# A four-layer graph network with attention, message passing and layer normalization

A Trainium2 kernel in raw Bass, and a series of changes to it. Each change is traced through the code, then its result is given.

The kernel handles the input graphs in groups of G = 2 and pipelines two groups: `group(i, j)` runs the first layer of group i (`front`) beside the later three layers of group j = i - 1 (`back`). Each compute engine traces group(0, None), group(1, 0), a loop over the middle groups and group(None, ITERS - 1), while the sync engine loads inputs and stores `xout`. The tensor engine does transposes and matmuls into eight named PSUM banks, the scalar engine copies out high parts, the vector engine takes low parts and statistics, and gpsimd builds masks and normalizes. Buffers such as `mvb`, `rsb` and `ysb` exist once and serve several layers of every group. After set-up, order between engines comes from semaphores whose thresholds grow with the group index, and `Steps` gives vector and gpsimd a completion wait between dependent instructions of their own.

## The inputs

The reference program's inputs, by name, type and shape:

~~~text
x: float32 [64, 128, 256]
adj: float32 [64, 128, 128]
nodemask: bool [64, 128]
L0_gnn_W_qkv: float32 [256, 1536]
L0_gnn_W_out: float32 [512, 256]
L0_gnn_b_out: float32 [256]
L1_gnn_W1: float32 [512, 256]
L1_gnn_b1: float32 [512]
L1_gnn_gamma: float32 [512]
L1_gnn_beta: float32 [512]
L1_gnn_W2: float32 [256, 512]
L1_gnn_b2: float32 [256]
L2_gnn_Wv: float32 [256, 256]
L2_gnn_bv: float32 [256]
L2_gnn_aw: float32 [512, 1]
L2_gnn_ab: float32 [1]
L2_gnn_Wk: float32 [3, 256, 256]
L2_gnn_bk: float32 [3, 256]
L3_gnn_W: float32 [256, 512]
~~~

## The kernel

This version passes the check below. Parts that the changes do not touch are left out, as marked.

~~~python
from contextlib import ExitStack
import concourse.bass as bass
from concourse import mybir
F32 = mybir.dt.float32
F32R = mybir.dt.float32r
BF16 = mybir.dt.bfloat16
U8 = mybir.dt.uint8
ALU = mybir.AluOpType
ACT = mybir.ActivationFunctionType
AX_X = mybir.AxisListType.X
AX_XY = mybir.AxisListType.XY
P = 128
HEADS = 8
DH = 64
MIX = 0.33
LN_EPS = 1e-5
DEG_EPS = 1e-6
DEN_EPS = 1e-12
TINY = 1.2e-38
SLOPE = 0.2
BIG = float(2.0 ** 100)
def gnn_stack_kernel(nc, x, adj, nodemask, W_qkv, W_out, b_out, W1, b1, gamma, beta, W2, b2,
                     Wv, bv, aw, ab, Wk, bk, W3, out):
    NG, N, D = x.shape
    G = 2
    ITERS = NG // G
    DC = D // P
    INNER = HEADS * DH
    IC = INNER // P
    DHID = W1.shape[0]
    HC = DHID // P
    QKB = 2 * INNER // P
    SCALE = float(DH) ** -0.5
    VX = DH + 1
    assert N == P and D == 256 and DHID == 512 and INNER == 512 and QKB == 8
    ctx = ExitStack()
    with ctx:
        free = nc.sbuf_bytes_remaining - 64
        arena = ctx.enter_context(nc.sbuf_tensor("arena", [P, free // 4], F32))
# ... lines 40 to 50 left out
        def pair(name, shape):
            return at(name + "_hi", shape, F32R), at(name + "_lo", shape, F32R)
# ... lines 53 to 86 left out
        HT = at("HT", [P, G, P])
        BHT = at("BHT", [P, G, P])
        DHn = at("DHn", [P, G, P])
        DHT = at("DHT", [P, G, P])
        AT = at("AT", [P, G, P])
# ... lines 92 to 168 left out
        PS = ctx.enter_context(nc.psum_tensor("PS", [P, 8, 512], F32))
        bA, bB, bD, bC, bE, bP, bQ, bR = range(8)
        def sem(name):
            return ctx.enter_context(nc.semaphore(name))
# ... lines 173 to 180 left out
        set_wji = sem("set_wji")
        set_pe = sem("set_pe")
        set_copy = sem("set_copy")
        set_hi = sem("set_hi")
# ... lines 185 to 191 left out
        (dve_xT0, dve_HT, dve_wone, dve_m33, dve_Be, dve_Dn, dve_DH, dve_vo, dve_sub, dve_O, dve_OT, dve_y0, dve_mv0,
         dve_deg) = (sem("dve_" + n) for n in ("xT0", "HT", "wone", "m33", "Be", "Dn", "DH", "vo", "sub", "O", "OT", "y0",
                                                "mv0", "deg"))
        (pool_mrow, pool_mbc, pool_resid0, pool_BHT, pool_gate, pool_gT, pool_x1, pool_adjTb) = (
            sem("pool_" + n) for n in ("mrow", "mbc", "resid0", "BHT", "gate", "gT", "x1", "adjTb"))
        (pe_ax, pe_h, pe_hT, pe_y1, pe_xT2, pe_Z01, pe_Z2, pe_si, pe_T1, pe_T2, pe_xT3, pe_Z3, pe_T3) = (
            sem("pe_" + n) for n in ("ax", "h", "hT", "y1", "xT2", "Z01", "Z2", "si", "T1", "T2", "xT3", "Z3", "T3"))
        (act_ax, act_relu, act_hT, act_xT2, act_Z1, act_Z2, act_E, act_Y, act_xT3, act_za, act_zb) = (
            sem("act_" + n) for n in ("ax", "relu", "hT", "xT2", "Z1", "Z2", "E", "Y", "xT3", "za", "zb"))
        (dve_ax, dve_hb, dve_mvh, dve_hT, dve_mv1, dve_xT2, dve_Z0, dve_Z2, dve_sj, dve_al, dve_Y, dve_Yl, dve_o2,
         dve_mv2, dve_xT3, dve_zb, dve_o3, dve_mv3) = (
            sem("dve_" + n) for n in ("ax", "hb", "mvh", "hT", "mv1", "xT2", "Z0", "Z2", "sj", "al", "Y", "Yl", "o2",
                                      "mv2", "xT3", "zb", "o3", "mv3"))
        (pool_u, pool_resid1, pool_hn, pool_x2, pool_x3, pool_aT, pool_out) = (
            sem("pool_" + n) for n in ("u", "resid1", "hn", "x2", "x3", "aT", "out"))
        dve_fstep, dve_bstep, pool_fstep, pool_bstep = (
            sem(n) for n in ("dve_fstep", "dve_bstep", "pool_fstep", "pool_bstep"))
        DVE_FSTEPS, DVE_BSTEPS, POOL_FSTEPS, POOL_BSTEPS = 7 + 3 * G, 2 + 13 * G, 3 + 2 * G, 1 + 10 * G
        class Steps:
            def __init__(self, eng, signal, i, per_group):
                self.eng, self.signal, self.i, self.per_group, self.n = eng, signal, i, per_group, 0
            def done(self, ins):
                self.n += 1
                ins.then_inc(self.signal, 1)
                self.eng.wait_ge(self.signal, self.i * self.per_group + self.n)
        raw = wqkv_raw
        splits = []
        for c in range(DC):
            splits.append((raw[:, c, :, 0:2, :].rearrange("p h t d -> p t h d"), wqk[0][:, c], wqk[1][:, c], None,
                           (ld_wqkv, 16)))
        for c in range(DC):
            splits.append((raw[:, c, :, 2, :], wvo[0][:, c, 0:INNER].rearrange("p (h d) -> p h d", h=HEADS),
                           wvo[1][:, c, 0:INNER].rearrange("p (h d) -> p h d", h=HEADS), None, (ld_wqkv, 16)))
        splits.append((wout_raw[:], wout[0][:], wout[1][:], None, (ld_wout, 16)))
        for k in range(2):
            splits.append((wk_raw[:, k], wk01[0][:, :, k, :], wk01[1][:, :, k, :], None, (ld_wk, 48)))
        splits.append((wk_raw[:, 2], wk2[0][:, :, 0:D], wk2[1][:, :, 0:D], None, (ld_wk, 48)))
        splits.append((wji[:, 0, :], wk2[0][:, :, D], wk2[1][:, :, D], None, (set_wji, 1)))
        for c in range(DC):
            splits.append((wji[:, 1, c:c + 1].to_broadcast([P, P]), wi[0][:, c, :], wi[1][:, c, :], None,
                           (set_wji, 1)))
        SET_WVT, SET_W2T, SET_W1, SET_W3, SET_WVO, SET_BW, SET_MASK = 1, 2, 3, 4, 5, 6, 7
        for c in range(DC):
            splits.append((PS[:, 2 + c, :], w1t[0][:, c], w1t[1][:, c], None, (set_pe, SET_W1)))
        for c in range(DC):
            splits.append((PS[:, 4 + c, :].rearrange("p (t o) -> p t o", t=2), w3t[0][:, c], w3t[1][:, c], None,
                           (set_pe, SET_W3)))
        splits.append((PS[:, bQ, :].rearrange("p (c d) -> p c d", c=DC), wvo[0][:, :, INNER:], wvo[1][:, :, INNER:],
                       None, (set_pe, SET_WVO)))
        for k in range(HC):
            splits.append((w2T_raw[:, k], w2t[0][:, k], w2t[1][:, k], gamma_c[:, k:k + 1], (set_copy, 2)))
        N_SPLITS = len(splits)
        N_COPIES = 4
        N_SMALL = 3
        xg = x.rearrange("g n d -> n g d")
        ag = adj.rearrange("g n m -> n g m")
        og = out.rearrange("g n d -> n g d")
        mask_rows = nodemask.rearrange("(i g) n -> i (g n)", g=G)
        def set_up_done(eng):
            eng.wait_ge(set_hi, N_SPLITS)
            eng.wait_ge(set_lo, N_SPLITS)
            eng.wait_ge(set_copy, N_COPIES)
            eng.wait_ge(set_small, N_SMALL)
            eng.wait_ge(pool_const, 16)
        dve_past, pool_past = sem("dve_past"), sem("pool_past")
        def settle(eng):
            eng.sem_inc(dve_past if eng is nc.vector else pool_past, 1)
        block = ctx.enter_context(nc.Block())
        @block.sync
        def _(sp):
            sp.dma_start(wqkv_raw[:].rearrange("p c h t d -> p c (h t d)"),
                         W_qkv.rearrange("(c p) n -> p c n", p=P)).then_inc(ld_wqkv, 16)
            sp.dma_start(w2_raw[:], W2.rearrange("(c p) n -> p c n", p=P)).then_inc(ld_w2, 16)
            sp.dma_start(w1_raw[:], W1.rearrange("(c p) n -> p c n", p=P)).then_inc(ld_w1, 16)
            sp.dma_start(wout_raw[:], W_out.rearrange("(c p) n -> p c n", p=P)).then_inc(ld_wout, 16)
            sp.dma_start(w3_raw[:], W3.rearrange("(c p) n -> p c n", p=P)).then_inc(ld_w3, 16)
# ... lines 268 to 274 left out
            load_group(0)
            with sp.Fori(0, ITERS - 1) as i:
                sp.wait_ge(pe_adjT, i + 1)
                sp.wait_ge(pe_xT0, i + 1)
# ... lines 279 to 281 left out
                sp.wait_ge(pool_mbc, i + 1)
                sp.wait_ge(pool_mrow, i * 4 + 4)
                load_group(i + 1)
                sp.wait_ge(pool_out, i * G + G)
                sp.dma_start(og[:, bass.ds(i * G, G), :], xout[:]).then_inc(y_out, 16)
            sp.wait_ge(pool_out, ITERS * G)
            sp.dma_start(og[:, (ITERS - 1) * G:, :], xout[:]).then_inc(y_out, 16)
            sp.wait_ge(y_out, 16 * ITERS)
        @block.tensor
        def _(pe):
            def mm3(dst, lhs, rhs, start=True, stop=True):
                pe.matmul(dst, lhs[0], rhs[0], start=start, stop=False)
                pe.matmul(dst, lhs[0], rhs[1], start=False, stop=False)
                return pe.matmul(dst, lhs[1], rhs[0], start=False, stop=stop)
            def both(t, *index):
                return t[0][index], t[1][index]
            A = slice(None)
            def set_up():
                pe.wait_ge(ident_ok, 2)
                pe.wait_ge(set_flat, 1)
                for k in range(IC):
                    for c in range(DC):
                        last = pe.transpose(PS[:, bA + k // 2, (k % 2) * D + c * P:(k % 2) * D + (c + 1) * P],
                                            wv_flat[:, c, k * P:(k + 1) * P], ident[:])
                last.then_inc(set_pe, 1)
                pe.wait_ge(ld_w2, 16)
                for k in range(HC):
                    for c in range(DC):
                        last = pe.transpose(PS[:, bQ + k // 2, (k % 2) * D + c * P:(k % 2) * D + (c + 1) * P],
                                            w2_raw[:, c, k * P:(k + 1) * P], ident[:])
                last.then_inc(set_pe, 1)
                pe.wait_ge(ld_w1, 16)
                for c in range(DC):
                    for k in range(HC):
                        last = pe.transpose(PS[:, 2 + c, k * P:(k + 1) * P], w1_raw[:, k, c * P:(c + 1) * P], ident[:])
                last.then_inc(set_pe, 1)
                pe.wait_ge(ld_w3, 16)
                for c in range(DC):
                    for t in range(2):
                        for o in range(DC):
                            last = pe.transpose(PS[:, 4 + c, t * D + o * P:t * D + (o + 1) * P],
                                                w3_raw[:, o, t * D + c * P:t * D + (c + 1) * P], ident[:])
                last.then_inc(set_pe, 1)
                pe.wait_ge(set_copy, 2)
                pe.wait_ge(ld_wout, 16)
                for c in range(DC):
                    for k in range(IC):
                        last = pe.matmul(PS[:, bQ, c * D:(c + 1) * D], wvT[:, k, c * P:(c + 1) * P], wout_raw[:, k, :],
                                         start=(k == 0), stop=(k == IC - 1))
                last.then_inc(set_pe, 1)
                pe.wait_ge(set_beta, 1)
                for k in range(HC):
                    last = pe.matmul(PS[:, bR, 0:D], beta_bc[:, k, :], w2T_raw[:, k, :],
                                     start=(k == 0), stop=(k == HC - 1))
                last.then_inc(set_pe, 1)
                pe.wait_ge(set_maskf, 1)
                pe.transpose(PS[:, bA, 0:NG], maskf[:], ident[0:NG, 0:NG]).then_inc(set_pe, 1)
            def adjT_(i):
                pe.wait_ge(a_in, i * 16 + 16)
                for g in range(G):
                    last = pe.transpose(PS[:, bA, g * P:(g + 1) * P], adj_in[:, g, :], ident[:])
                last.then_inc(pe_adjT, 1)
            def xT0_(i):
                pe.wait_ge(x_in, i * 16 + 16)
                pe.wait_ge(dve_y0, i * G)
                for c in range(DC):
                    for g in range(G):
                        last = pe.transpose(PS[:, bB, (c * G + g) * P:(c * G + g + 1) * P],
                                            xin[:, g, c * P:(c + 1) * P], ident[:])
                last.then_inc(pe_xT0, 1)
            def qk_(i, k):
                bank = (bC, bD, bE, bC)[k]
                if k == 0:
                    pe.wait_ge(act_xT0, i + 1)
# ... lines 356 to 372 left out
            def v_(i, g):
                if g == 0:
                    pe.wait_ge(act_qk, i * 4 + 2)
                else:
                    pe.wait_ge(act_qk, i * 4 + 4)
                bv_, bo_ = ((bB, bD), (bE, bC))[g]
                for c in range(DC):
                    last = mm3(PS[:, bv_, :], both(xT0, A, c, g), both(wvo, A, c, slice(0, INNER)),
                               start=(c == 0), stop=(c == DC - 1))
                last.then_inc(pe_v, 1)
                for c in range(DC):
                    last = mm3(PS[:, bo_, 0:D], both(xT0, A, c, g), both(wvo, A, c, slice(INNER, INNER + D)),
                               start=(c == 0), stop=(c == DC - 1))
                last.then_inc(pe_vo, 1)
# ... lines 387 to 397 left out
            def S_(i, t):
                if t == 0:
                    pe.wait_ge(pool_mrow, i * 4 + 4)
                pe.wait_ge(act_v, i * G + t + 1)
                pe.wait_ge(act_vo, i * G + t + 1)
# ... lines 403 to 450 left out
            def ax_(j, g):
                if g == 1:
                    pe.wait_ge(dve_o3, j * G)
                pe.wait_ge(pool_x1, j * G + g + 1)
                pe.wait_ge(act_AT, j + 1)
                for c in range(DC):
# ... lines 457 to 466 left out
            def hT_(j, g):
                pe.wait_ge(pool_hn, j * G + g + 1)
                for k in range(HC):
                    last = pe.matmul(PS[:, (bQ, bR)[g], k * P:(k + 1) * P], hid[:, g, k * P:(k + 1) * P], AT[:, g, :],
                                     start=True, stop=True)
                last.then_inc(pe_hT, 1)
# ... lines 473 to 527 left out
            def T3_(j, g):
# ... lines 529 to 531 left out
                pe.wait_ge(dve_zb, j * G + g + 1)
                mm3(PS[:, (bQ, bE)[g], 0:D], both(aT, A, g), both(zb, A, g)).then_inc(pe_T3, 1)
            def group(i, j):
                F, B = i is not None, j is not None
# ... lines 536 to 592 left out
                if B:
                    xT_(j, x3, pool_x3, pe_xT3)
                if F:
                    W_(i, 1)
                if B:
                    Z3_(j, 0)
                    Z3_(j, 1)
                    T3_(j, 0)
                    T3_(j, 1)
            set_up()
            set_up_done(pe)
            group(0, None)
            group(1, 0)
            with pe.Fori(1, ITERS - 1) as j:
                group(j + 1, j)
            group(None, ITERS - 1)
        @block.scalar
        def _(act):
            act.dma_start(wv2_raw[:], Wv.rearrange("(c p) n -> p c n", p=P)).then_inc(ld_vec, 16)
            act.dma_start(aw_bc[:], aw.rearrange("(t n) a -> t (n a)", t=2).partition_broadcast(P)).then_inc(ld_vec, 16)
            act.dma_start(bv_bc[:], bv.partition_broadcast(P)).then_inc(ld_vec, 16)
            act.dma_start(ab_bc[:], ab.partition_broadcast(P)).then_inc(ld_vec, 16)
            act.dma_start(bk_raw[:], bk.partition_broadcast(P)).then_inc(ld_vec, 16)
            act.dma_start(bout_bc[:], b_out.partition_broadcast(P)).then_inc(ld_vec, 16)
            act.dma_start(b1_bc[:], b1.partition_broadcast(P)).then_inc(ld_vec, 16)
            act.dma_start(b2_bc[:], b2.partition_broadcast(P)).then_inc(ld_vec, 16)
# ... lines 619 to 622 left out
            def set_up():
                def move(dst, src, n):
                    act.wait_ge(set_pe, n)
                    act.activation(dst, src, copy).then_inc(set_copy, 1)
                act.wait_ge(ld_gb, 32)
                move(wvT[:].rearrange("p (b k) d -> p b (k d)", b=2), PS[:, bA:bA + 2, :], SET_WVT)
                move(w2T_raw[:].rearrange("p (b k) d -> p b (k d)", b=2), PS[:, bQ:bQ + 2, :], SET_W2T)
                for n, (src, hi, lo, factor, (ready, value)) in enumerate(splits):
                    act.wait_ge(ready, value)
                    if factor is None:
                        act.activation(hi, src, copy).then_inc(set_hi, 1)
                    else:
                        act.activation(hi, src, copy, scale=factor).then_inc(set_hi, 1)
                move(bw_bc[:], PS[:, bR, 0:D], SET_BW)
                move(mask33[:], PS[:, bA, 0:NG], SET_MASK)
            def adjT_(i):
                act.wait_ge(pe_adjT, i + 1)
                act.wait_ge(pool_adjTb, i)
                act.activation(adjT[:].rearrange("p g n -> p (g n)"), PS[:, bA, 0:G * P], copy).then_inc(act_adjT, 1)
            def xT0_(i):
                act.wait_ge(pe_xT0, i + 1)
                act.activation(xT0[0][:].rearrange("p c g n -> p (c g n)"), PS[:, bB, :], copy).then_inc(act_xT0, 1)
            def gate_(i):
                act.wait_ge(act_adjT, i + 1)
                act.wait_ge(pool_gT, i)
                act.activation(gate[:], adjT[:], ACT.Exp, scale=-1.0).then_inc(act_gate, 1)
            def qk_(i, k):
                act.wait_ge(pe_qk, i * 4 + k + 1)
                act.activation(qk[:, 2 * k:2 * k + 2].rearrange("p m g n -> p (m g n)"),
                               PS[:, (bC, bD, bE, bC)[k], :], copy).then_inc(act_qk, 1)
            def v_(i, g):
                bv_, bo_ = ((bB, bD), (bE, bC))[g]
                act.wait_ge(pe_v, i * G + g + 1)
                act.activation(vext[:, g, :, 0:DH], PS[:, bv_, :].rearrange("p (h d) -> p h d", h=HEADS), copy)\
# ... lines 657 to 660 left out
            def DHT_(i):
                act.wait_ge(pe_DHT, i + 1)
                act.activation(DHT[:].rearrange("p g n -> p (g n)"), PS[:, bA, 0:G * P], copy).then_inc(act_DHT, 1)
            def AT_(i):
                act.wait_ge(pe_AT, i + 1)
                act.activation(AT[:].rearrange("p g n -> p (g n)"), PS[:, bA, 0:G * P], copy).then_inc(act_AT, 1)
            def exp_(i, t):
                act.wait_ge(dve_sub, i * G + t + 1)
                act.activation(prob[:, t], prob[:, t], ACT.Exp, scale=SCALE).then_inc(act_exp, 1)
            def PT_(i, t):
                act.wait_ge(pe_PT, i * G + t + 1)
                act.activation(probT[:].rearrange("p (b k) n -> p b (k n)", b=2), PS[:, bB:bD + 1, :], copy)\
                    .then_inc(act_PT, 1)
            def OT_(i, t):
                act.wait_ge(pe_OT, i * G + t + 1)
                act.activation(oT[0][:].rearrange("p k n -> p (k n)"), PS[:, bQ, :], copy).then_inc(act_OT, 1)
            def ax_(j, g):
                act.wait_ge(pe_ax, j * G + g + 1)
                act.activation(axT[0][:, g].rearrange("p c n -> p (c n)"), PS[:, (bP, bQ)[g], 0:D], copy)\
                    .then_inc(act_ax, 1)
            def relu_(j, g):
                act.wait_ge(dve_hb, j * G + g + 1)
                act.activation(hid[:, g], hid[:, g], ACT.Relu).then_inc(act_relu, 1)
            def hT_(j, g):
                act.wait_ge(pe_hT, j * G + g + 1)
                act.activation(hT[0][:, g].rearrange("p k n -> p (k n)"), PS[:, (bQ, bR)[g], :], copy)\
                    .then_inc(act_hT, 1)
            def xT_(j, pe_done, done):
                act.wait_ge(pe_done, j + 1)
                act.activation(xT2[0][:].rearrange("p c g n -> p (c g n)"), PS[:, bR, :], copy).then_inc(done, 1)
            def Z_(j, g):
                act.wait_ge(pe_Z01, j * G + g + 1)
                act.activation(z1[:, g], PS[:, (bP, bR)[g], D:2 * D], copy).then_inc(act_Z1, 1)
                act.wait_ge(pe_Z2, j * G + g + 1)
                act.activation(z2[0][:, g, 0:D], PS[:, (bQ, bA)[g], 0:D], copy).then_inc(act_Z2, 1)
            def E_(j, g):
                act.wait_ge(pe_si, j + 1)
# ... lines 698 to 701 left out
            def Y_(j, g):
                act.wait_ge(dve_Y, j * G + g + 1)
                act.activation(yT[0][:, g], yv[:, g], copy).then_inc(act_Y, 1)
# ... lines 705 to 708 left out
            def group(i, j):
                F, B = i is not None, j is not None
                if F:
                    adjT_(i)
                    xT0_(i)
                if B:
                    ax_(j, 0)
                    ax_(j, 1)
                if F:
                    qk_(i, 0)
                    qk_(i, 1)
                    gate_(i)
                if B:
                    relu_(j, 0)
                if F:
                    qk_(i, 2)
                if B:
                    relu_(j, 1)
                if F:
                    qk_(i, 3)
                    v_(i, 0)
                if B:
                    hT_(j, 0)
                if F:
                    DHT_(i)
                if B:
                    hT_(j, 1)
                if F:
                    v_(i, 1)
                    AT_(i)
                if B:
                    xT_(j, pe_xT2, act_xT2)
                if F:
                    exp_(i, 0)
                if B:
                    Z_(j, 0)
                if F:
                    PT_(i, 0)
                    exp_(i, 1)
                if B:
                    Z_(j, 1)
                    E_(j, 0)
                    E_(j, 1)
                if F:
                    PT_(i, 1)
                    OT_(i, 0)
                if B:
                    Y_(j, 0)
                    Y_(j, 1)
                if F:
                    OT_(i, 1)
                if B:
                    xT_(j, pe_xT3, act_xT3)
                    Z3_(j, 0)
                    Z3_(j, 1)
            set_up()
            set_up_done(act)
            group(0, None)
            group(1, 0)
            with act.Fori(1, ITERS - 1) as j:
                group(j + 1, j)
            group(None, ITERS - 1)
        @block.vector
        def _(dve):
            def f32(t):
                return t.bitcast(F32)
            def set_up():
                dve.wait_ge(ld_wqkv, 16)
                dve.tensor_copy(wv_flat[:].rearrange("p c (h d) -> p c h d", h=HEADS), wqkv_raw[:, :, :, 2, :])\
                    .then_inc(set_flat, 1)
                dve.wait_ge(ld_mask, 16)
                dve.tensor_scalar(maskf[:], mask8[:], MIX, None, ALU.mult).then_inc(set_maskf, 1)
                dve.wait_ge(ld_gb, 32)
                dve.tensor_copy(beta_bc[:], beta_c[:].unsqueeze(2).to_broadcast([P, HC, P])).then_inc(set_beta, 1)
                dve.wait_ge(ld_vec, 16 * 8)
                for t in range(2):
                    dve.tensor_tensor(prod[:, t], wv2_raw[:], aw_bc[:, t:t + 1, :].to_broadcast([P, DC, D]), ALU.mult)\
                        .then_inc(set_prod, 1)
                dve.wait_ge(set_prod, 2)
                dve.tensor_reduce(wji[:], prod[:], AX_X, ALU.add).then_inc(set_wji, 1)
                dve.tensor_tensor(bprod[:], aw_bc[:], bv_bc[:].unsqueeze(1).to_broadcast([P, 2, D]), ALU.mult)\
                    .then_inc(set_prod, 1)
                dve.wait_ge(set_prod, 3)
                dve.tensor_reduce(bsum[:], bprod[:], AX_XY, ALU.add).then_inc(set_small, 1)
                dve.wait_ge(set_small, 1)
                dve.tensor_tensor(gate_c[:], bsum[:], ab_bc[:], ALU.add).then_inc(set_small, 1)
                dve.tensor_reduce(bk_bc[:], bk_raw[:].rearrange("p k d -> p d k"), AX_X, ALU.add).then_inc(set_small, 1)
                for n, (src, hi, lo, factor, (ready, value)) in enumerate(splits):
                    dve.wait_ge(set_hi, n + 1)
                    dve.wait_ge(ready, value)
                    if factor is None:
                        dve.tensor_tensor(lo, src, f32(hi), ALU.subtract).then_inc(set_lo, 1)
                    else:
                        dve.scalar_tensor_tensor(lo, src, factor, f32(hi), ALU.mult, ALU.subtract).then_inc(set_lo, 1)
            def low_part(lo, src, hi, hi_ready, value, done):
                dve.wait_ge(hi_ready, value)
                dve.tensor_tensor(lo, src, f32(hi), ALU.subtract).then_inc(done, 1)
            def stats(step, src, st, mv, done):
                step.done(dve.bn_stats(st, src))
                settle(dve)
                dve.bn_aggr(mv, st).then_inc(done, 1)
            def front(i):
                step = Steps(dve, dve_fstep, i, DVE_FSTEPS)
                def xT0_():
                    low_part(xT0[1][:].rearrange("p c g n -> p (c g n)"), PS[:, bB, :],
                             xT0[0][:].rearrange("p c g n -> p (c g n)"), act_xT0, i + 1, dve_xT0)
# ... lines 815 to 838 left out
                def vo_(g):
                    dve.wait_ge(act_vo, i * G + g + 1)
                    dve.scalar_tensor_tensor(vo[1][:, g], PS[:, (bD, bC)[g], 0:D], m33[:, g:g + 1], f32(vo[0][:, g]),
                                             ALU.mult, ALU.subtract).then_inc(dve_vo, 1)
                def scores(t):
                    dve.wait_ge(pe_S, i * G + t + 1)
                    return (PS[:, bB:bD + 1, :], PS[:, bC:bE + 1, :])[t].rearrange("p b (h n) -> p b h n", n=P)
                def max_(t):
                    s = scores(t)
                    step.done(dve.tensor_reduce(m8[:, t].rearrange("p (b h) -> p b h", b=2), s, AX_X, ALU.max))
# ... lines 849 to 853 left out
                def O_(t):
                    dve.wait_ge(pe_PV, i * G + t + 1)
                    o = PS[:, bC:bE + 1, 0:HEADS // 2 * VX].rearrange("p b (h d) -> p b h d", d=VX)
                    step.done(dve.reciprocal(rl[:, t], o[:, :, :, DH]))
                    dve.tensor_tensor(osb[:].rearrange("p (b h) d -> p b h d", b=2), o[:, :, :, 0:DH],
                                      rl[:, t].unsqueeze(3).to_broadcast([P, 2, HEADS // 2, DH]), ALU.mult)\
                        .then_inc(dve_O, 1)
                def OT_(t):
                    low_part(oT[1][:].rearrange("p k n -> p (k n)"), PS[:, bQ, :],
                             oT[0][:].rearrange("p k n -> p (k n)"), act_OT, i * G + t + 1, dve_OT)
                def y0_(t):
# ... lines 865 to 868 left out
                    stats(step, ys0[:, t], st0[:, t], mv0[:, t], dve_mv0)
                return step, xT0_, incidence, Dn_, vo_, max_, sub_, O_, OT_, y0_
            def back(j):
                step = Steps(dve, dve_bstep, j, DVE_BSTEPS)
                def ax_(g):
                    low_part(axT[1][:, g].rearrange("p c n -> p (c n)"), PS[:, (bP, bQ)[g], 0:D],
                             axT[0][:, g].rearrange("p c n -> p (c n)"), act_ax, j * G + g + 1, dve_ax)
                def hb_(g):
                    dve.wait_ge(pe_h, j * G + g + 1)
                    dve.tensor_tensor(hid[:, g], PS[:, (bR, bP)[g], :], b1_bc[:], ALU.add).then_inc(dve_hb, 1)
                def hstats_(g):
                    dve.wait_ge(act_relu, j * G + g + 1)
                    dve.wait_ge(pool_out, j * G)
                    stats(step, hid[:, g], stb[:, g], mvb[:, g], dve_mvh)
                def hT_(g):
                    low_part(hT[1][:, g].rearrange("p k n -> p (k n)"), PS[:, (bQ, bR)[g], :],
                             hT[0][:, g].rearrange("p k n -> p (k n)"), act_hT, j * G + g + 1, dve_hT)
                def y1_(g):
                    dve.wait_ge(pe_y1, j * G + g + 1)
                    dve.wait_ge(pool_resid1, j * G + g + 1)
                    step.done(dve.tensor_tensor(ysb[:, g], PS[:, (bP, bQ)[g], 0:D], resid[:, g], ALU.add))
                    stats(step, ysb[:, g], stb[:, g], mvb[:, g], dve_mv1)
                def xT_(hi_ready, done):
                    low_part(xT2[1][:].rearrange("p c g n -> p (c g n)"), PS[:, bR, :],
                             xT2[0][:].rearrange("p c g n -> p (c g n)"), hi_ready, j + 1, done)
                def Z_(g):
                    dve.wait_ge(act_Z1, j * G + g + 1)
                    dve.tensor_tensor(z0[:, g], PS[:, (bP, bR)[g], 0:D], bk_bc[:], ALU.add).then_inc(dve_Z0, 1)
                    low_part(z2[1][:, g, 0:D], PS[:, (bQ, bA)[g], 0:D], z2[0][:, g, 0:D], act_Z2, j * G + g + 1,
                             dve_Z2)
                    s = PS[:, (bQ, bA)[g], D:D + 1]
                    step.done(dve.tensor_tensor(sj[:, g, 0:1], s, gate_c[:], ALU.add))
                    dve.tensor_scalar(sj[:, g, 1:2], sj[:, g, 0:1], SLOPE, None, ALU.mult).then_inc(dve_sj, 1)
# ... lines 902 to 916 left out
                def Yl_(g):
                    low_part(yT[1][:, g], yv[:, g], yT[0][:, g], act_Y, j * G + g + 1, dve_Yl)
# ... lines 919 to 925 left out
                def deg_():
                    step.done(dve.tensor_scalar(degb[:], degf[:], DEG_EPS, None, ALU.max))
                    step.done(dve.reciprocal(degb[:], degb[:]))
                def zb_(g):
                    dve.wait_ge(act_za, j * G + g + 1)
                    low_part(zb[1][:, g], PS[:, (bP, bA)[g], D:2 * D], zb[0][:, g], act_zb, j * G + g + 1, dve_zb)
                def o3_(g):
                    dve.wait_ge(pe_T3, j * G + g + 1)
                    dve.scalar_tensor_tensor(ysb[:, g], PS[:, (bQ, bE)[g], 0:D], degb[:, g:g + 1], za[:, g],
                                             ALU.mult, ALU.add).then_inc(dve_o3, 1)
                    dve.wait_ge(dve_o3, j * G + g + 1)
# ... lines 937 to 939 left out
            def group(i, j):
                F, B = i is not None, j is not None
# ... lines 942 to 1006 left out
                if B:
                    zb_(0)
                    zb_(1)
                    o3_(0)
                    o3_(1)
                if F:
                    assert fstep.n == DVE_FSTEPS, fstep.n
                if B:
                    assert bstep.n == DVE_BSTEPS, bstep.n
            set_up()
            set_up_done(dve)
            group(0, None)
            group(1, 0)
            with dve.Fori(1, ITERS - 1) as j:
                group(j + 1, j)
            group(None, ITERS - 1)
        @block.gpsimd
        def _(pool):
            def set_up():
                pool.memset(ident[:], 0.0).then_inc(ident_ok, 1)
                pool.wait_ge(ident_ok, 1)
                pool.affine_select(out=ident[:], in_=ident[:], compare_op=ALU.not_equal, fill=1.0, base=0,
                                   pattern=[[-1, P]], channel_multiplier=1).then_inc(ident_ok, 1)
                pool.memset(vext[:, :, :, DH:VX], 1.0 / MIX).then_inc(pool_const, 1)
                pool.memset(z2[0][:, :, D:D + 2].bitcast(F32), 1.0).then_inc(pool_const, 1)
                pool.memset(z2[1][:, :, D:D + 2].bitcast(F32), 0.0).then_inc(pool_const, 1)
                pool.memset(wone[:, :, 1:2], 1.0).then_inc(pool_const, 1)
                pool.memset(wk2[0][:, :, D + 1:D + 2].bitcast(F32), 0.0).then_inc(pool_const, 1)
                pool.memset(wk2[1][:, :, D + 1:D + 2].bitcast(F32), 0.0).then_inc(pool_const, 1)
                pool.memset(mhalf[:], -0.5).then_inc(pool_const, 1)
                pool.memset(eps_c[:], LN_EPS).then_inc(pool_const, 1)
                pool.memset(mrow_l[:], 0.0).then_inc(pool_const, 1)
                pool.memset(mrow_r[:], 0.0).then_inc(pool_const, 1)
                for col, first, second in ((0, BIG, 1.0), (1, -BIG, 0.0), (2, 0.0, BIG), (3, 1.0, -BIG)):
                    pool.memset(mask_ab[:, col:col + 1], second).then_inc(pool_const, 1)
                for base in (0, DH):
                    pool.wait_ge(pool_const, 14)
                    for col, first in enumerate((BIG, -BIG, 0.0, 1.0)):
                        last = pool.memset(mask_ab[base:base + 1, col:col + 1], first)
                    last.then_inc(pool_const, 1)
            def norm(step, j, mv, rs, src, dst, done):
                step.done(pool.tensor_tensor(rs[:, 0:1], mv[:, 1:2], eps_c[:], ALU.add))
                step.done(pool.tensor_tensor(rs[:, 1:2], rs[:, 0:1], mhalf[:], ALU.pow))
                settle(pool)
                pool.tensor_scalar(dst, src, mv[:, 0:1], rs[:, 1:2], ALU.subtract, ALU.mult).then_inc(done, 1)
            def front(i):
                step = Steps(pool, pool_fstep, i, POOL_FSTEPS)
                def mask_(j):
                    pool.wait_ge(m_in, i * 16 + 16)
                    pool.wait_ge(pe_S, i * G)
                    pool.wait_ge(pool_x1, i * G)
                    if j is not None:
                        pool.wait_ge(pool_out, j * G)
                    settle(pool)
                    for base in (0, DH):
                        rows = mask_bc8[base:base + 2, :]
                        for dst, a in ((mrow_l, 0), (mrow_r, 2)):
                            pool.tensor_scalar(dst[base:base + 2].rearrange("p g n -> p (g n)"), rows,
                                               mask_ab[base:base + 2, a:a + 1], mask_ab[base:base + 2, a + 1:a + 2],
                                               ALU.mult, ALU.add).then_inc(pool_mrow, 1)
                    pool.wait_ge(pool_mrow, i * 4 + 4)
                    settle(pool)
                    pool.tensor_copy(mbc[:], mask_bc8[:]).then_inc(pool_mbc, 1)
                def operator():
                    pool.wait_ge(dve_Be, i + 1)
                    settle(pool)
                    for g in range(G):
                        pool.tensor_scalar(BHT[:, g], HT[:, g], Be[:, g:g + 1], None, ALU.mult)\
                            .then_inc(pool_BHT, 1)
                def resid_():
                    pool.wait_ge(x_in, i * 16 + 16)
                    pool.tensor_tensor(ys0[:], xin[:], bout_bc[:].unsqueeze(1).to_broadcast([P, G, D]), ALU.add)\
                        .then_inc(pool_resid0, 1)
                def gate_():
                    pool.wait_ge(act_gate, i + 1)
                    pool.wait_ge(pool_mbc, i + 1)
                    flat = gate[:].rearrange("p g n -> p (g n)")
                    step.done(pool.tensor_tensor(gate[:], gate[:], adjT[:], ALU.add))
                    step.done(pool.tensor_tensor(flat, flat, mbc[:], ALU.mult))
                    settle(pool)
                    step.done(pool.tensor_copy(gT[0][:], gate[:]))
                    pool.tensor_tensor(gT[1][:], gate[:], gT[0][:].bitcast(F32), ALU.subtract).then_inc(pool_gT, 1)
                def x1_(t):
                    pool.wait_ge(dve_mv0, i * G + t + 1)
                    norm(step, i, mv0[:, t], rs0[:, t], ys0[:, t], x1[:, t], pool_x1)
                def carry():
                    pool.wait_ge(dve_al, i * G)
                    settle(pool)
                    pool.tensor_copy(adjTb[:], adjT[:]).then_inc(pool_adjTb, 1)
                return step, mask_, operator, resid_, gate_, x1_, carry
            def back(j):
                step = Steps(pool, pool_bstep, j, POOL_BSTEPS)
                def resid_(g):
                    pool.wait_ge(dve_Dn, j + 1)
                    settle(pool)
                    pool.tensor_scalar(resid[:, g], bw_bc[:], rA[:, g:g + 1], None, ALU.mult).then_inc(pool_u, 1)
                    pool.wait_ge(pool_u, j * G + g + 1)
                    step.done(pool.tensor_tensor(resid[:, g], resid[:, g], b2_bc[:], ALU.add))
                    pool.wait_ge(pool_x1, j * G + g + 1)
                    step.done(pool.tensor_tensor(resid[:, g], resid[:, g], x1[:, g], ALU.add))
                    pool.tensor_tensor(resid[:, g], resid[:, g], x1[:, g], ALU.add).then_inc(pool_resid1, 1)
                def hn_(g):
                    pool.wait_ge(dve_mvh, j * G + g + 1)
                    norm(step, j, mvb[:, g], rsb[:, g], hid[:, g], hid[:, g], pool_hn)
                def x2_(g):
                    pool.wait_ge(dve_mv1, j * G + g + 1)
                    norm(step, j, mvb[:, g], rsb[:, g], ysb[:, g], x2[:, g], pool_x2)
                def x3_(g):
                    pool.wait_ge(dve_mv2, j * G + g + 1)
                    norm(step, j, mvb[:, g], rsb[:, g], ysb[:, g], x3[:, g], pool_x3)
                def out_(g):
                    pool.wait_ge(dve_mv3, j * G + g + 1)
                    if g == 0:
                        pool.wait_ge(y_out, j * 16)
                    norm(step, j, mvb[:, g], rsb[:, g], ysb[:, g], xout[:, g], pool_out)
                def aT_():
                    pool.wait_ge(pe_T3, j * G)
                    settle(pool)
                    step.done(pool.tensor_copy(aT[0][:], adjTb[:]))
                    pool.tensor_tensor(aT[1][:], adjTb[:], aT[0][:].bitcast(F32), ALU.subtract).then_inc(pool_aT, 1)
                return step, resid_, hn_, x2_, x3_, out_, aT_
            def group(i, j):
                F, B = i is not None, j is not None
                if F:
                    fstep, mask_, operator, fresid_, gate_, x1_, carry = front(i)
                if B:
                    bstep, resid_, hn_, x2_, x3_, out_, aT_ = back(j)
                if F:
                    mask_(j)
                if B:
                    resid_(0)
                    resid_(1)
                    hn_(0)
                    hn_(1)
                if F:
                    operator()
                    fresid_()
                if B:
                    x2_(0)
                    x2_(1)
                if F:
                    gate_()
                if B:
                    aT_()
                    x3_(0)
                    x3_(1)
                if F:
                    if B:
                        pool.wait_ge(pool_aT, j + 1)
                    carry()
                    x1_(0)
                    x1_(1)
                if B:
                    out_(0)
                    out_(1)
                if F:
                    assert fstep.n == POOL_FSTEPS, fstep.n
                if B:
                    assert bstep.n == POOL_BSTEPS, bstep.n
            set_up()
            set_up_done(pool)
            group(0, None)
            group(1, 0)
            with pool.Fori(1, ITERS - 1) as j:
                group(j + 1, j)
            group(None, ITERS - 1)
_INS = ['x', 'adj', 'nodemask', 'L0_gnn_W_qkv', 'L0_gnn_W_out', 'L0_gnn_b_out', 'L1_gnn_W1', 'L1_gnn_b1',
        'L1_gnn_gamma', 'L1_gnn_beta', 'L1_gnn_W2', 'L1_gnn_b2', 'L2_gnn_Wv', 'L2_gnn_bv', 'L2_gnn_aw', 'L2_gnn_ab',
        'L2_gnn_Wk', 'L2_gnn_bk', 'L3_gnn_W']
def kernel(**inputs):
    import numpy as _np
    import concourse.bacc as _bacc
    from concourse import mybir as _mybir
    from concourse.bass_utils import run_bass_kernel_spmd as _run
    nc = _bacc.Bacc("TRN2", target_bir_lowering=False, num_devices=1)
    arrays, args = {}, []
    for name in _INS:
# ... lines 1184 to 1187 left out
        args.append(nc.dram_tensor(f"in_{name}_dram", a.shape, _mybir.dt.from_np(a.dtype), kind="ExternalInput").ap())
    shape = tuple(inputs["x"].shape)
    args.append(nc.dram_tensor("out_0_dram", shape, _mybir.dt.float32, kind="ExternalOutput").ap())
# ... lines 1191 to 1194 left out
~~~

## The check

Each version is built for the chip and then run in the instruction-level simulator with its race detector on. The run must end, and the outputs must be finite and agree with the reference within bounds. A version can fail by a data race (a PSUM bank conflict among them), a semaphore race, a deadlock, NaN or inf, wrong values, a read of memory that it has not written, or a refusal by the build. The simulator fills memory that was never written with NaN and refuses most reads of bytes that still belong to an earlier tile.

## Change 1, to the kernel above

~~~diff
--- before.py
+++ after.py
@@ -602,8 +602,7 @@
             set_up()
             set_up_done(pe)
             group(0, None)
-            group(1, 0)
-            with pe.Fori(1, ITERS - 1) as j:
+            with pe.Fori(0, ITERS - 1) as j:
                 group(j + 1, j)
             group(None, ITERS - 1)
         @block.scalar
@@ -764,8 +763,7 @@
             set_up()
             set_up_done(act)
             group(0, None)
-            group(1, 0)
-            with act.Fori(1, ITERS - 1) as j:
+            with act.Fori(0, ITERS - 1) as j:
                 group(j + 1, j)
             group(None, ITERS - 1)
         @block.vector
@@ -878,7 +876,6 @@
                     dve.tensor_tensor(hid[:, g], PS[:, (bR, bP)[g], :], b1_bc[:], ALU.add).then_inc(dve_hb, 1)
                 def hstats_(g):
                     dve.wait_ge(act_relu, j * G + g + 1)
-                    dve.wait_ge(pool_out, j * G)
                     stats(step, hid[:, g], stb[:, g], mvb[:, g], dve_mvh)
                 def hT_(g):
                     low_part(hT[1][:, g].rearrange("p k n -> p (k n)"), PS[:, (bQ, bR)[g], :],
@@ -1016,8 +1013,7 @@
             set_up()
             set_up_done(dve)
             group(0, None)
-            group(1, 0)
-            with dve.Fori(1, ITERS - 1) as j:
+            with dve.Fori(0, ITERS - 1) as j:
                 group(j + 1, j)
             group(None, ITERS - 1)
         @block.gpsimd
@@ -1166,8 +1162,7 @@
             set_up()
             set_up_done(pool)
             group(0, None)
-            group(1, 0)
-            with pool.Fori(1, ITERS - 1) as j:
+            with pool.Fori(0, ITERS - 1) as j:
                 group(j + 1, j)
             group(None, ITERS - 1)
 _INS = ['x', 'adj', 'nodemask', 'L0_gnn_W_qkv', 'L0_gnn_W_out', 'L0_gnn_b_out', 'L1_gnn_W1', 'L1_gnn_b1',
~~~

The change folds the peeled group(1, 0) into a loop from 0 on the tensor, scalar, vector and gpsimd engines, and removes the wait on pool_out from hstats_. Two things are to be checked: whether out_ of one group has read mvb before hstats_ of the next group rewrites it, and whether every semaphore threshold in group(j + 1, j) is right at j = 0.

`hstats_` calls `stats`, whose `bn_aggr(mv, st)` writes `mvb[:, g]` on dve. `out_` calls `norm`, whose first line reads `mv[:, 1:2]` of that buffer on pool. Apart from dve's own `Steps`, `hstats_` now waits only for `act_relu`; `relu_` waits for `dve_hb`, `hb_` for `pe_h`, and what the tensor engine takes from pool in `ax_` is `pool_x1` at j * G + g + 1.

Take the final group(None, ITERS - 1). Its `pool_x1` counts come from `x1_(0)` and `x1_(1)` in group(ITERS - 1, ITERS - 2), which pool calls before `out_(0)`. With both counts given and `out_(0)` still held at `y_out`, pe, act and dve can go through `ax_`, `hb_` and `relu_` to `bn_aggr`. The write to `mvb` is then unordered with the read in `out_(0)`.

At j = 0 the loop has i = 1, so `pool_x1` is awaited at 1 and 2, `y_out` at 0, and `Steps` at one front's count plus n in the front and at n in the back, exactly as in the peeled call. The fold is right; the race on `mvb` remains.

Verdict: it fails with a data race.

Result: the version failed with a data race.

~~~text
RaceCondition: Single-core race (core 0)
WRITE(mvb_157) without proper synchronization with prior op READ(mvb_157) which is Pool instruction #1686, but this WRITE is only synchronized with Pool instructions through #1685.
Prior Instruction I-2259 :  PL TensorTensor wait:S[y_out]>=R[Pool_tmp_2256] out=[dt.float32@rsb_158_set:[[4, 128], [1, 1]]] in=[dt.float32@mvb_157_set+1:[[4, 128], [1, 1]], dt.float32@eps_c_77_set:[[1, 128], [1, 1]]] op=AluOpType.add  update:S[pool_bstep]++1
Current Instruction I-1859 : DVE BNStatsAggregate out=[dt.float32@mvb_157_set:[[4, 128], [1, 2]]] in=[dt.float32@stb_156_set:[[12, 128], [1, 6]]]  update:S[dve_mvh]++1
~~~

## Change 2, to the kernel above

~~~diff
--- before.py
+++ after.py
@@ -602,8 +602,7 @@
             set_up()
             set_up_done(pe)
             group(0, None)
-            group(1, 0)
-            with pe.Fori(1, ITERS - 1) as j:
+            with pe.Fori(0, ITERS - 1) as j:
                 group(j + 1, j)
             group(None, ITERS - 1)
         @block.scalar
@@ -764,8 +763,7 @@
             set_up()
             set_up_done(act)
             group(0, None)
-            group(1, 0)
-            with act.Fori(1, ITERS - 1) as j:
+            with act.Fori(0, ITERS - 1) as j:
                 group(j + 1, j)
             group(None, ITERS - 1)
         @block.vector
@@ -1016,8 +1014,7 @@
             set_up()
             set_up_done(dve)
             group(0, None)
-            group(1, 0)
-            with dve.Fori(1, ITERS - 1) as j:
+            with dve.Fori(0, ITERS - 1) as j:
                 group(j + 1, j)
             group(None, ITERS - 1)
         @block.gpsimd
@@ -1166,8 +1163,7 @@
             set_up()
             set_up_done(pool)
             group(0, None)
-            group(1, 0)
-            with pool.Fori(1, ITERS - 1) as j:
+            with pool.Fori(0, ITERS - 1) as j:
                 group(j + 1, j)
             group(None, ITERS - 1)
 _INS = ['x', 'adj', 'nodemask', 'L0_gnn_W_qkv', 'L0_gnn_W_out', 'L0_gnn_b_out', 'L1_gnn_W1', 'L1_gnn_b1',
~~~

The change drops the separately traced group(1, 0) on the tensor, scalar, vector and gpsimd engines and starts their loops at 0. Two things are to be checked: whether the wait thresholds in group(j + 1, j), such as j * G on pool_out, are right at j = 0, and whether each engine still runs every group exactly once and in the same order.

`group` tests only `is not None`, so a loop register takes the same branches as the number 0. At j = 0 the loop has i = 1: `hstats_` waits for `act_relu` at 1 and 2 and `pool_out` at 0, `out_(0)` for `y_out` at 0, act's `adjT_` for `pe_adjT` at 2. No back group precedes this one, so 0 is the right count for `pool_out` and `y_out`. `Steps` multiplies `self.i * self.per_group`: on pool the front waits at 7 + n, after the 7 steps of group(0, None), and the back at n. These are the numbers of the peeled call.

The peeled form ran group(1, 0) and then j = 1 to ITERS - 2. `Fori(0, ITERS - 1)` runs j = 0 to ITERS - 2, so fronts 1 to ITERS - 1 and backs 0 to ITERS - 2 occur once each, in ascending order, between group(0, None) and group(None, ITERS - 1). All four engines carry this same list. The wait of `hstats_` on `pool_out` stands in every trip and in the final group.

Verdict: it passes the check.

Result: the version passed the check.

## Change 3, to the kernel above

~~~diff
--- before.py
+++ after.py
@@ -764,8 +764,7 @@
             set_up()
             set_up_done(act)
             group(0, None)
-            group(1, 0)
-            with act.Fori(1, ITERS - 1) as j:
+            with act.Fori(0, ITERS - 1) as j:
                 group(j + 1, j)
             group(None, ITERS - 1)
         @block.vector
@@ -1016,8 +1015,7 @@
             set_up()
             set_up_done(dve)
             group(0, None)
-            group(1, 0)
-            with dve.Fori(1, ITERS - 1) as j:
+            with dve.Fori(0, ITERS - 1) as j:
                 group(j + 1, j)
             group(None, ITERS - 1)
         @block.gpsimd
~~~

The change moves group(1, 0) into the loop on the scalar and vector engines, while the tensor and gpsimd engines keep it peeled. Two things are to be checked: whether all four engines still issue the same sequence of groups, and whether the thresholds that act and dve compute from the loop register at j = 0 equal those of the peeled call.

act and dve now issue group(0, None), loop trips j = 0 to ITERS - 2, and group(None, ITERS - 1). pe and pool issue group(0, None), group(1, 0), trips j = 1 to ITERS - 2, and the same last group. Both lists hold every front and every back once, in the same order. The Trainium skill's big-picture page says that engines have their own instruction streams and synchronize only through semaphores, so it is the count of increments that must match, and it does.

At j = 0, i is 1. act's `adjT_` waits for `pe_adjT` at 2 and `pool_adjTb` at 1, and `relu_` for `dve_hb` at 1 and 2. dve's `hstats_` waits for `act_relu` at 1 and 2 and `pool_out` at 0. Its `Steps` wait for `dve_fstep` at 13 + n and `dve_bstep` at n, since DVE_FSTEPS is 13 and DVE_BSTEPS is 28. The literals 1 and 0 give these same values. Trip j = 1 continues with 26 + n and 28 + n, so no count is skipped.

Verdict: it passes the check.

Result: the version passed the check.

## Change 4, to the kernel above

~~~diff
--- before.py
+++ after.py
@@ -878,7 +878,6 @@
                     dve.tensor_tensor(hid[:, g], PS[:, (bR, bP)[g], :], b1_bc[:], ALU.add).then_inc(dve_hb, 1)
                 def hstats_(g):
                     dve.wait_ge(act_relu, j * G + g + 1)
-                    dve.wait_ge(pool_out, j * G)
                     stats(step, hid[:, g], stb[:, g], mvb[:, g], dve_mvh)
                 def hT_(g):
                     low_part(hT[1][:, g].rearrange("p k n -> p (k n)"), PS[:, (bQ, bR)[g], :],
~~~

The change removes the wait on pool_out from hstats_ on the vector engine. Two things are to be checked: whether y1_ rewrites ysb only after the previous group's out_ has read it, and whether another chain of semaphores makes hstats_ rewrite mvb only after that same out_ has read it.

`y1_` writes `ysb[:, g]` after a wait for `pool_resid1` at j * G + g + 1. That increment sits on the last instruction of `resid_(g)`, which pool issues after both `out_` calls of the previous group. By the Trainium skill's GPSIMD page a core goes on to the next instruction when its share of the last is done, and an instruction completes when all eight cores are done. At that increment `out_` has read `ysb`, so this place holds.

`hstats_` is left with `act_relu`. `relu_` waits for `dve_hb`, `hb_` for `pe_h`, and `ax_` on pe takes `pool_x1` at j * G + g + 1 from pool. In the final group(None, ITERS - 1) these counts stem from `x1_` in group(ITERS - 1, ITERS - 2), and there pool calls `x1_(0)` and `x1_(1)` ahead of `out_(0)`. The count can be full while `out_(0)` still waits on `y_out` before `norm` reads `mv[:, 1:2]`. dve then reaches `bn_aggr` and writes `mvb[:, 0]` unordered with that read: a data race on `mvb`.

Verdict: it fails with a data race.

Result: the version failed with a data race.

~~~text
RaceCondition: Single-core race (core 0)
WRITE(mvb_157) without proper synchronization with prior op READ(mvb_157) which is Pool instruction #1686, but this WRITE is only synchronized with Pool instructions through #1685.
Prior Instruction I-3057 :  PL TensorTensor wait:S[y_out]>=R[Pool_tmp_3054] out=[dt.float32@rsb_158_set:[[4, 128], [1, 1]]] in=[dt.float32@mvb_157_set+1:[[4, 128], [1, 1]], dt.float32@eps_c_77_set:[[1, 128], [1, 1]]] op=AluOpType.add  update:S[pool_bstep]++1
Current Instruction I-2529 : DVE BNStatsAggregate out=[dt.float32@mvb_157_set:[[4, 128], [1, 2]]] in=[dt.float32@stb_156_set:[[12, 128], [1, 6]]]  update:S[dve_mvh]++1
~~~

## Change 5, on top of change 2

~~~diff
--- before.py
+++ after.py
@@ -232,12 +232,13 @@
                            (set_wji, 1)))
         SET_WVT, SET_W2T, SET_W1, SET_W3, SET_WVO, SET_BW, SET_MASK = 1, 2, 3, 4, 5, 6, 7
         for c in range(DC):
-            splits.append((PS[:, 2 + c, :], w1t[0][:, c], w1t[1][:, c], None, (set_pe, SET_W1)))
+            splits.append((PS[:, bC + c, :], w1t[0][:, c], w1t[1][:, c], None, (set_pe, SET_W1)))
         for c in range(DC):
-            splits.append((PS[:, 4 + c, :].rearrange("p (t o) -> p t o", t=2), w3t[0][:, c], w3t[1][:, c], None,
+            splits.append((PS[:, bE + c, :].rearrange("p (t o) -> p t o", t=2), w3t[0][:, c], w3t[1][:, c], None,
                            (set_pe, SET_W3)))
-        splits.append((PS[:, bQ, :].rearrange("p (c d) -> p c d", c=DC), wvo[0][:, :, INNER:], wvo[1][:, :, INNER:],
-                       None, (set_pe, SET_WVO)))
+        for c in range(DC):
+            splits.append((PS[:, bQ, c * D:(c + 1) * D], wvo[0][:, c, INNER:], wvo[1][:, c, INNER:], None,
+                           (set_pe, SET_WVO)))
         for k in range(HC):
             splits.append((w2T_raw[:, k], w2t[0][:, k], w2t[1][:, k], gamma_c[:, k:k + 1], (set_copy, 2)))
         N_SPLITS = len(splits)
@@ -313,13 +314,13 @@
                 pe.wait_ge(ld_w1, 16)
                 for c in range(DC):
                     for k in range(HC):
-                        last = pe.transpose(PS[:, 2 + c, k * P:(k + 1) * P], w1_raw[:, k, c * P:(c + 1) * P], ident[:])
+                        last = pe.transpose(PS[:, bC + c, k * P:(k + 1) * P], w1_raw[:, k, c * P:(c + 1) * P], ident[:])
                 last.then_inc(set_pe, 1)
                 pe.wait_ge(ld_w3, 16)
                 for c in range(DC):
                     for t in range(2):
                         for o in range(DC):
-                            last = pe.transpose(PS[:, 4 + c, t * D + o * P:t * D + (o + 1) * P],
+                            last = pe.transpose(PS[:, bE + c, t * D + o * P:t * D + (o + 1) * P],
                                                 w3_raw[:, o, t * D + c * P:t * D + (c + 1) * P], ident[:])
                 last.then_inc(set_pe, 1)
                 pe.wait_ge(set_copy, 2)
~~~

The change addresses the set-up banks of W1 and W3 by bC and bE instead of 2 and 4, and splits the wvo entry of splits into one per c. Two things are to be checked: whether the W1 and W3 transposes occupy disjoint banks until their splits have read them, and whether set_hi, set_lo and N_SPLITS agree on the number of entries.

`bA, bB, bD, bC, bE, bP, bQ, bR = range(8)` puts bD before bC, so bC is 3 and bE is 4. The W1 transposes now go to banks 3 and 4, the W3 transposes to banks 4 and 5. Bank 4 takes both W1's c = 1 and W3's c = 0.

pe's last W1 transpose brings `set_pe` to 3. pe then waits only for `ld_w3` and writes W3's c = 0 over columns 0 to 511 of bank 4. act, at the split with `(set_pe, SET_W1)`, waits for `set_pe` at 3 and reads `PS[:, bC + c, :]` with c = 1, the same bank. The count 3 says nothing about the W3 transposes, so act's read and pe's writes are unordered. The Trainium skill's PSUM page calls two engines on one bank and quadrant a collision; `w1t` could also take W3 data.

The `wvo` entry becomes two. `N_SPLITS` is `len(splits)`, act adds one `set_hi` and dve one `set_lo` per entry of that same list, so the counts agree. Bank 4 decides.

Verdict: it fails with a data race.

Result: the version failed with a data race.

~~~text
PsumBankConflict: PSUM bank conflict (core 0): Activation READ(PS) and the earlier PE WRITE(PS) both use PSUM bank 4, partitions 0-31, and nothing orders them: the earlier instruction is PE instruction #28 and engine Activation is only synchronized with PE instructions through #24. Two engines may not access one 2048-byte PSUM bank within the same 32-partition quadrant at the same time, reads included and whether or not their bytes overlap (here partitions 0-127 on PE and 0-127 on Activation): the bank is one single-ported RAM per partition and the hardware does not arbitrate. On trn2 the NEFF runs to completion and NRT reports TRAINIUM_NC_ERROR_TYPE_PSUM_COLLISION (NRT_EXEC_COMPLETED_WITH_ERR, code 1004), a colliding read can return corrupted data and a colliding Activation or DVE write is mostly dropped; measured for every pairing of a PE write, an Activation read or write and a DVE read or write in one block, clean across quadrants and across banks. Order the two with a semaphore wait, or put them on different banks. (neuron-cc's scheduler fences such pairs, in a pass concourse does not run; Tile serializes the accesses to each PSUM bank.)
[cut]
~~~
